# A change to a kernel

A Trainium2 kernel in Tile for eight cores. Each change is traced through the code before it is run; then its result is given, and at the end why.

## The inputs

From the reference program:

~~~python
kernel_name = 'mk_xattn_seq_d1_seqx_r2_07db13'
_drawn_inputs = setup_float32
def setup_float32(seed: int=0):
    np.random.seed(seed)
    _w = jnp.asarray
    def _rec_inputs():
        import jax
        import jax.numpy as jnp
        _rk = jax.random.key(0)
        x = -7.109e-05 + 0.9999 * jax.random.normal(jax.random.fold_in(_rk, 1), (8, 224, 512), jnp.float32)
        _lenS = 224 - jax.random.randint(jax.random.fold_in(_rk, 7), (8,), 0, max(1, 224 // 4) + 1, jnp.int32)
        _lenS2 = 750 - jax.random.randint(jax.random.fold_in(_rk, 8), (8,), 0, max(1, 750 // 4) + 1, jnp.int32)
        _ctx_1024P = jax.random.normal(jax.random.fold_in(_rk, 11), (8, 16, 512), jnp.float32)
        _ctx_1024c = jax.random.dirichlet(jax.random.fold_in(_rk, 511), 0.3 * jnp.ones((16,), jnp.float32), (8, 750))
        _ctx_1024t = jnp.einsum('bsk,bkd->bsd', _ctx_1024c, _ctx_1024P)
        _ctx_1024t = _ctx_1024t * jax.lax.rsqrt(jnp.mean(jnp.square(_ctx_1024t)) + 1e-12) * 0.953939
        ctx_1024 = -5.72187e-05 + 0.999849 * (_ctx_1024t + 0.3 * jax.random.normal(jax.random.fold_in(_rk, 611), (8, 750, 512), jnp.float32))
        return (x, ctx_1024)
    x, ctx_1024 = _rec_inputs()
    def _L0_xattn_setup():
        import jax, jax.numpy as jnp
        import numpy as np
        TOPK = 10
        NUM_HEADS = 16
        key = jax.random.key(0)
        ks = jax.random.split(key, 8)
        B, N, S, D = (32, 1024, 1024, 512)
        sc = 1.0 / np.sqrt(D)
        return {'base_hidden': jax.random.normal(ks[0], (B, N, D), jnp.float32), 'scaffold_hidden': jax.random.normal(ks[1], (B, S, D), jnp.float32), 'in_proj_w': jax.random.normal(ks[2], (3 * D, D), jnp.float32) * sc, 'in_proj_b': jax.random.normal(ks[3], (3 * D,), jnp.float32) * 0.02, 'out_w': jax.random.normal(ks[4], (D, D), jnp.float32) * sc, 'out_b': jax.random.normal(ks[5], (D,), jnp.float32) * 0.02, 'score_w': jax.random.normal(ks[6], (1, D), jnp.float32) * sc, 'score_b': jax.random.normal(ks[7], (1,), jnp.float32) * 0.02}
    _L0_xattn_all = _L0_xattn_setup()
    _L0_xattn_in = {k: v for k, v in _L0_xattn_all.items() if k in ('in_proj_w', 'in_proj_b', 'out_w', 'out_b', 'score_w', 'score_b')}
    del _L0_xattn_all
    return {'x': x, 'ctx_1024': ctx_1024, 'L0_xattn_in_proj_w': _L0_xattn_in['in_proj_w'], 'L0_xattn_in_proj_b': _L0_xattn_in['in_proj_b'], 'L0_xattn_out_w': _L0_xattn_in['out_w'], 'L0_xattn_out_b': _L0_xattn_in['out_b'], 'L0_xattn_score_w': _L0_xattn_in['score_w'], 'L0_xattn_score_b': _L0_xattn_in['score_b']}
def setup_float32(seed=0):
    import zlib
    import numpy as np
    out = dict(_drawn_inputs(seed))
    spreads = {}
    factors = {'L0_xattn_in_proj_b': 8.0, 'L0_xattn_out_b': 8.0}
    for name, (base, spread) in spreads.items():
        noise = np.random.default_rng([zlib.crc32(name.encode()), seed]).standard_normal(out[name].shape)
        drawn = base * np.exp(spread * noise) if base else spread * noise
        out[name] = jnp.asarray(drawn.astype(out[name].dtype))
    for name, factor in factors.items():
        out[name] = (out[name] * factor).astype(out[name].dtype)
    return out
def setup_inputs():
    return {k: jnp.asarray(v).astype(jnp.bfloat16) for k, v in setup_float32(0).items()}
~~~

## The kernel

This version passes the check below.

~~~python
import numpy as np
import concourse.bass as bass
import concourse.tile as tile
from concourse import mybir
BF = mybir.dt.bfloat16
F32 = mybir.dt.float32
I32 = mybir.dt.int32
U32 = mybir.dt.uint32
ALU = mybir.AluOpType
ACTF = mybir.ActivationFunctionType
AX = mybir.AxisListType
B, N, D, S, H, DH, K = 8, 224, 512, 750, 16, 32, 10
NT = 112
KC = [128] * 5 + [110]
def input_shard_spec():
    return {"ctx_1024": (("core_a", "core_b", "hbm"), None, None)}
def kernel(tc, ins, outs):
    nc = tc.nc
    x, ctx = ins["x"], ins["ctx_1024"]
    w_in, b_in = ins["L0_xattn_in_proj_w"], ins["L0_xattn_in_proj_b"]
    w_out, b_out = ins["L0_xattn_out_w"], ins["L0_xattn_out_b"]
    w_sc = ins["L0_xattn_score_w"]
    out = outs[0]
    scale = 1.0 / np.sqrt(np.float32(DH))
    pid = nc.sync.partition_id()
    with tc.sbuf_pool(name="sb", bufs=1) as sb, tc.psum_pool(name="tp", bufs=2) as tp, tc.psum_pool(
        name="mm", bufs=2
    ) as mm, tc.psum_pool(name="lg", bufs=2) as lg:
        x_sb = sb.tile([NT, 2, D], BF, name="x_sb")
        nc.sync.dma_start(
            out=x_sb[:], in_=x[bass.ds(pid, 1), :, :].rearrange("b (t p) d -> p (b t) d", p=NT)
        )
        ws_row = sb.tile([1, D], BF, name="ws_row")
        nc.scalar.dma_start(out=ws_row[:], in_=w_sc[:, :])
        bin_row = sb.tile([1, 3 * D], BF, name="bin_row")
        nc.scalar.dma_start(out=bin_row[:], in_=b_in[:].rearrange("(o d) -> o d", o=1))
        bo_row = sb.tile([1, D], BF, name="bo_row")
        nc.scalar.dma_start(out=bo_row[:], in_=b_out[:].rearrange("(o d) -> o d", o=1))
        wq_sb = sb.tile([128, 4, D], BF, name="wq_sb")
        nc.scalar.dma_start(out=wq_sb[:], in_=w_in[0:D, :].rearrange("(c p) d -> p c d", p=128))
        c_sb = sb.tile([128, 6, D], BF, name="c_sb")
        nc.sync.dma_start(
            out=c_sb[:, 0:5, :], in_=ctx[0, 0:640, :].rearrange("(c p) d -> p c d", p=128)
        )
        nc.sync.dma_start(out=c_sb[:110, 5, :], in_=ctx[0, 640:750, :])
        wk_sb = sb.tile([128, 4, D], BF, name="wk_sb")
        nc.scalar.dma_start(out=wk_sb[:], in_=w_in[D : 2 * D, :].rearrange("(c p) d -> p c d", p=128))
        wv_sb = sb.tile([128, 4, D], BF, name="wv_sb")
        nc.scalar.dma_start(out=wv_sb[:], in_=w_in[2 * D :, :].rearrange("(c p) d -> p c d", p=128))
        wo_sb = sb.tile([128, 4, D], BF, name="wo_sb")
        nc.scalar.dma_start(out=wo_sb[:], in_=w_out[:, :].rearrange("(c p) d -> p c d", p=128))
        outf = out[:, :, :].rearrange("b n d -> (b n) d")
        nc.sync.dma_start(out=outf, in_=x[:, :, :].rearrange("b n d -> (b n) d"))
        ident = sb.tile([128, 128], BF, name="ident")
        nc.gpsimd.memset(ident[:], 0.0)
        nc.gpsimd.affine_select(
            out=ident[:], in_=ident[:], compare_op=ALU.not_equal, fill=1.0, base=0,
            pattern=[[-1, 128]], channel_multiplier=1,
        )
        ones = sb.tile([1, 128], BF, name="ones")
        nc.vector.memset(ones[:], 1.0)
        eye = sb.tile([NT, 2, N], F32, name="eye")
        nc.gpsimd.memset(eye[:], 0.0)
        low = sb.tile([NT, 2, N], F32, name="low")
        nc.gpsimd.memset(low[:], 1.0)
        for t in range(2):
            nc.gpsimd.affine_select(
                out=eye[:, t, :], in_=eye[:, t, :], compare_op=ALU.not_equal, fill=1.0, base=t * NT,
                pattern=[[-1, N]], channel_multiplier=1,
            )
            nc.gpsimd.affine_select(
                out=low[:, t, :], in_=low[:, t, :], compare_op=ALU.is_gt, fill=0.0, base=t * NT,
                pattern=[[-1, N]], channel_multiplier=1,
            )
        iota10 = sb.tile([NT, K], F32, name="iota10")
        nc.gpsimd.iota(iota10[:], pattern=[[1, K]], base=0, channel_multiplier=0,
                       allow_small_or_imprecise_dtypes=True)
        rowid = sb.tile([NT, 2], BF, name="rowid")
        nc.gpsimd.iota(rowid[:], pattern=[[NT, 2]], base=0, channel_multiplier=1,
                       allow_small_or_imprecise_dtypes=True)
        boff_i = sb.tile([80, 1], I32, name="boff_i")
        nc.gpsimd.iota(boff_i[:], pattern=[[0, 1]], base=0, channel_multiplier=1)
        boff = sb.tile([80, 1], F32, name="boff")
        nc.gpsimd.memset(boff[:], 0.0)
        for r in range(1, 8):
            step = sb.tile([80, 1], F32, name=f"step{r}")
            nc.gpsimd.memset(step[:], float(N))
            nc.gpsimd.affine_select(
                out=step[:], in_=step[:], compare_op=ALU.is_ge, fill=0.0, base=-10 * r,
                pattern=[[0, 1]], channel_multiplier=1,
            )
            nc.gpsimd.tensor_add(boff[:], boff[:], step[:])
        hm = sb.tile([128, 4, K], F32, name="hm")
        nc.gpsimd.memset(hm[:], 0.0)
        for j in range(4):
            nc.gpsimd.memset(hm[32 * j : 32 * j + 32, j, :], 1.0)
        def transpose_in(dst, src, nch, rows):
            for k in range(nch):
                r = rows[k]
                ps = tp.tile([128, 4, 128], BF, name="tps")
                for c in range(4):
                    nc.tensor.transpose(ps[:, c, :r], src[:r, k, c * 128 : (c + 1) * 128], ident[:r, :r])
                off = sum(rows[:k])
                eng = nc.vector.tensor_copy if k % 2 == 0 else nc.scalar.copy
                eng(dst[:, :, off : off + r], ps[:, :, :r])
        xT = sb.tile([128, 4, N], BF, name="xT")
        transpose_in(xT, x_sb, 2, [NT, NT])
        wrep = sb.tile([128, 4, 128], BF, name="wrep")
        ps = mm.tile([128, 4, 128], F32, name="mmps")
        for c in range(4):
            nc.tensor.matmul(ps[:, c, :], lhsT=ws_row[:, c * 128 : (c + 1) * 128], rhs=ones[:], start=True, stop=True)
        nc.vector.tensor_copy(wrep[:], ps[:])
        srow = mm.tile([128, N], F32, name="mmps")
        for c in range(4):
            nc.tensor.matmul(srow[:], lhsT=wrep[:, c, :], rhs=xT[:, c, :], start=(c == 0), stop=(c == 3))
        sval = sb.tile([NT, 2], F32, name="sval")
        gt = sb.tile([NT, 2], F32, name="gt")
        eq = sb.tile([NT, 2], F32, name="eq")
        rank = sb.tile([NT, 2], F32, name="rank")
        onehot = sb.tile([NT, 2, K], BF, name="onehot")
        for t in range(2):
            junk = sb.tile([NT, N], F32, name=f"junk{t}")
            nc.vector.scalar_tensor_tensor(
                out=junk[:], in0=srow[:NT, :], scalar=1.0, in1=eye[:, t, :], op0=ALU.mult, op1=ALU.mult,
                accum_out=sval[:, t : t + 1],
            )
            junk2 = sb.tile([NT, N], F32, name=f"junk2{t}")
            nc.vector.tensor_scalar(
                out=junk2[:], in0=srow[:NT, :], scalar1=sval[:, t : t + 1], scalar2=0.0, op0=ALU.is_gt, op1=ALU.add,
                accum_out=gt[:, t : t + 1],
            )
            junk3 = sb.tile([NT, N], F32, name=f"junk3{t}")
            nc.vector.scalar_tensor_tensor(
                out=junk3[:], in0=srow[:NT, :], scalar=sval[:, t : t + 1], in1=low[:, t, :], op0=ALU.is_equal,
                op1=ALU.mult, accum_out=eq[:, t : t + 1],
            )
        nc.vector.tensor_add(rank[:], gt[:], eq[:])
        for t in range(2):
            nc.vector.tensor_scalar(
                out=onehot[:, t, :], in0=iota10[:], scalar1=rank[:, t : t + 1], scalar2=None, op0=ALU.is_equal,
            )
        ips = mm.tile([K, 1], F32, name="mmps")
        for t in range(2):
            nc.tensor.matmul(ips[:], lhsT=onehot[:, t, :], rhs=rowid[:, t : t + 1], start=(t == 0), stop=(t == 1))
        idx_mine = sb.tile([K, 1], F32, name="idx_mine")
        nc.vector.tensor_copy(idx_mine[:], ips[:])
        wqT = sb.tile([128, 4, D], BF, name="wqT")
        transpose_in(wqT, wq_sb, 4, [128] * 4)
        qall = sb.tile([NT, 2, D], BF, name="qall")
        for t in range(2):
            ps = mm.tile([NT, D], F32, name="mmps")
            nc.tensor.matmul(ps[:], lhsT=ones[:, :NT], rhs=bin_row[:, 0:D], start=True, stop=False)
            for c in range(4):
                nc.tensor.matmul(ps[:], lhsT=xT[:, c, t * NT : (t + 1) * NT], rhs=wqT[:, c, :], start=False, stop=(c == 3))
            nc.scalar.copy(qall[:, t, :], ps[:])
        cT = sb.tile([128, 4, S], BF, name="cT")
        transpose_in(cT, c_sb, 6, KC)
        qps = mm.tile([128, 4, K], F32, name="mmps")
        for g in range(4):
            for t in range(2):
                nc.tensor.matmul(qps[:, g, :], lhsT=qall[:, t, g * 128 : (g + 1) * 128], rhs=onehot[:, t, :],
                                 start=(t == 0), stop=(t == 1))
        qbd = sb.tile([128, 4, 4, K], BF, name="qbd")
        for g in range(4):
            nc.vector.tensor_tensor(
                out=qbd[:, g, :, :], in0=qps[:, g, :].unsqueeze(1).to_broadcast([128, 4, K]),
                in1=hm[:], op=ALU.mult,
            )
        qk = sb.tile([128, 4, 160], BF, name="qk")
        for half in range(2):
            ps = mm.tile([128, 2, 160], F32, name="mmps")
            for cc in range(2):
                c = half * 2 + cc
                for g in range(4):
                    nc.tensor.matmul(ps[:, cc, g * 40 : (g + 1) * 40], lhsT=wk_sb[:, g, c * 128 : (c + 1) * 128],
                                     rhs=qbd[:, g, :, :], start=True, stop=True)
            (nc.vector.tensor_copy if half == 0 else nc.scalar.copy)(qk[:, half * 2 : half * 2 + 2, :], ps[:])
        wvT = sb.tile([128, 4, D], BF, name="wvT")
        transpose_in(wvT, wv_sb, 4, [128] * 4)
        woT = sb.tile([128, 4, D], BF, name="woT")
        transpose_in(woT, wo_sb, 4, [128] * 4)
        pT = sb.tile([128, 6, 160], BF, name="pT")
        for h in range(2):
            L = lg.tile([80, 2, 512], F32, name="L")
            Lf = L[:].rearrange("p a b -> p (a b)")
            for (lo, n) in ((0, 512), (512, 238)):
                for c in range(4):
                    nc.tensor.matmul(Lf[:, lo : lo + n], lhsT=qk[:, c, h * 80 : (h + 1) * 80], rhs=cT[:, c, lo : lo + n],
                                     start=(c == 0), stop=(c == 3))
            mx = sb.tile([80, 1], F32, name=f"mx{h}")
            nc.vector.tensor_reduce(out=mx[:], in_=Lf[:, 0:S], axis=AX.X, op=ALU.max)
            nmx = sb.tile([80, 1], F32, name=f"nmx{h}")
            nc.vector.tensor_scalar_mul(nmx[:], mx[:], -float(scale))
            P = sb.tile([80, S], BF, name=f"P{h}")
            den = sb.tile([80, 1], F32, name=f"den{h}")
            nc.scalar.activation(P[:], Lf[:, 0:S], ACTF.Exp, bias=nmx[:], scale=float(scale), accum_out=den[:])
            rden = sb.tile([80, 1], F32, name=f"rden{h}")
            nc.vector.reciprocal(rden[:], den[:])
            dg = sb.tile([80, 80], BF, name=f"dg{h}")
            nc.vector.tensor_scalar(out=dg[:], in0=ident[:80, :80], scalar1=rden[:], scalar2=None, op0=ALU.mult)
            ps = mm.tile([128, 6, 80], F32, name="mmps")
            for k in range(6):
                r = KC[k]
                nc.tensor.matmul(ps[:r, k, :], lhsT=P[:, k * 128 : k * 128 + r], rhs=dg[:], start=True, stop=True)
            nc.vector.tensor_copy(pT[:, 0:5, h * 80 : (h + 1) * 80], ps[:, 0:5, :])
            nc.scalar.copy(pT[:110, 5, h * 80 : (h + 1) * 80], ps[:110, 5, :])
        uT = sb.tile([128, 4, 160], BF, name="uT")
        for half in range(2):
            ps = mm.tile([128, 2, 160], F32, name="mmps")
            for cc in range(2):
                c = half * 2 + cc
                for k in range(6):
                    r = KC[k]
                    nc.tensor.matmul(ps[:, cc, :], lhsT=c_sb[:r, k, c * 128 : (c + 1) * 128], rhs=pT[:r, k, :],
                                     start=(k == 0), stop=(k == 5))
            (nc.vector.tensor_copy if half == 0 else nc.scalar.copy)(uT[:, half * 2 : half * 2 + 2, :], ps[:])
        ops = mm.tile([128, 4, 4, K], F32, name="mmps")
        for g in range(4):
            nc.tensor.matmul(ops[:, g, :, :], lhsT=bin_row[:, 2 * D + g * 128 : 2 * D + (g + 1) * 128], rhs=ones[:, :40],
                             start=True, stop=False)
            for c in range(4):
                nc.tensor.matmul(ops[:, g, :, :], lhsT=wvT[:, c, g * 128 : (g + 1) * 128], rhs=uT[:, c, g * 40 : (g + 1) * 40],
                                 start=False, stop=(c == 3))
        oT = sb.tile([128, 4, K], BF, name="oT")
        for j in range(4):
            nc.vector.tensor_copy(oT[32 * j : 32 * j + 32, :, :], ops[32 * j : 32 * j + 32, :, j, :])
        fps = mm.tile([K, D], F32, name="mmps")
        nc.tensor.matmul(fps[:], lhsT=ones[:, :K], rhs=bo_row[:], start=True, stop=False)
        for c in range(4):
            nc.tensor.matmul(fps[:], lhsT=oT[:, c, :], rhs=woT[:, c, :], start=False, stop=(c == 3))
        mine = sb.tile([K, D], BF, name="mine")
        nc.vector.tensor_copy(mine[:], fps[:])
        idx_all = sb.tile([80, 1], F32, name="idx_all")
        rows_all = sb.tile([80, D], BF, name="rows_all")
        with tc.collective(replica_groups=[list(range(8))], shared_outs=[idx_all[:], rows_all[:]], sems=2) as cc:
            i0 = cc.remote_dma_broadcast_einops(idx_all[:], idx_mine[:], remote_sem=cc.sems[0], repeat="R q f -> S (R q) f")
            i1 = cc.remote_dma_broadcast_einops(rows_all[:], mine[:], remote_sem=cc.sems[1], repeat="R q f -> S (R q) f")
            cc.wait_inc(cc.sems[0], i0, acquire=[idx_all[:]])
            cc.wait_inc(cc.sems[1], i1, acquire=[rows_all[:]])
        idx_i = sb.tile([80, 1], U32, name="idx_i")
        nc.vector.tensor_tensor(out=idx_i[:], in0=idx_all[:], in1=boff[:], op=ALU.add)
        nc.gpsimd.indirect_dma_start(
            out=outf, out_offset=bass.IndirectOffsetOnAxis(ap=idx_i[:, :1], axis=0),
            in_=rows_all[:], in_offset=None,
        )
~~~

## The check

Each version is built for the chip and then run in the instruction-level simulator with its race detector on. The run must end, and the outputs must be finite and agree with the reference within bounds. A version can fail by a data race, a semaphore race, a deadlock, NaN or inf, wrong values, a read of memory that it has not written, or a refusal by the build. The simulator fills memory that was never written with NaN and refuses most reads of bytes that still belong to an earlier tile. Tile gives a tile its slot at its first write; tiles of one tag take their slots in the order in which the code first writes them, while other ready work may be reordered; a deadlock over slots is found when the kernel is built.

## Change 1, to the kernel above

~~~diff
--- before.py
+++ after.py
@@ -4,16 +4,19 @@
 from concourse import mybir
 BF = mybir.dt.bfloat16
 F32 = mybir.dt.float32
-I32 = mybir.dt.int32
 U32 = mybir.dt.uint32
 ALU = mybir.AluOpType
 ACTF = mybir.ActivationFunctionType
 AX = mybir.AxisListType
+ET = mybir.EngineType
 B, N, D, S, H, DH, K = 8, 224, 512, 750, 16, 32, 10
 NT = 112
 KC = [128] * 5 + [110]
+KOFF = [128 * i for i in range(6)]
+SA = 384
 def input_shard_spec():
-    return {"ctx_1024": (("core_a", "core_b", "hbm"), None, None)}
+    eight = ("core_a", "core_b", "hbm")
+    return {"ctx_1024": (eight, None, None), "L0_xattn_out_w": (("core_a", "core_b"), "hbm")}
 def kernel(tc, ins, outs):
     nc = tc.nc
     x, ctx = ins["x"], ins["ctx_1024"]
@@ -21,225 +24,262 @@
     w_out, b_out = ins["L0_xattn_out_w"], ins["L0_xattn_out_b"]
     w_sc = ins["L0_xattn_score_w"]
     out = outs[0]
-    scale = 1.0 / np.sqrt(np.float32(DH))
-    pid = nc.sync.partition_id()
-    with tc.sbuf_pool(name="sb", bufs=1) as sb, tc.psum_pool(name="tp", bufs=2) as tp, tc.psum_pool(
-        name="mm", bufs=2
-    ) as mm, tc.psum_pool(name="lg", bufs=2) as lg:
+    outf = out[:, :, :].rearrange("b n d -> (b n) d")
+    scale = float(1.0 / np.sqrt(np.float32(DH)))
+    v, a, pe, gp, sp = nc.vector, nc.scalar, nc.tensor, nc.gpsimd, nc.sync
+    with tc.sbuf_pool(name="sb", bufs=1) as sb, tc.psum_pool(name="lg", bufs=2) as lg, tc.psum_pool(
+        name="tp", bufs=2
+    ) as tp, tc.psum_pool(name="mm", bufs=2) as mm, tc.manual_schedule(
+        engines={ET.PE, ET.DVE, ET.Activation, ET.SP, ET.Pool}
+    ):
         x_sb = sb.tile([NT, 2, D], BF, name="x_sb")
-        nc.sync.dma_start(
-            out=x_sb[:], in_=x[bass.ds(pid, 1), :, :].rearrange("b (t p) d -> p (b t) d", p=NT)
-        )
+        wq_sb = sb.tile([128, 4, D], BF, name="wq_sb")
+        wk_sb = sb.tile([128, 4, D], BF, name="wk_sb")
+        wv_sb = sb.tile([128, 256], BF, name="wv_sb")
+        wo_sb = sb.tile([128, 256], BF, name="wo_sb")
+        c_sb = sb.tile([128, 6, D], BF, name="c_sb")
         ws_row = sb.tile([1, D], BF, name="ws_row")
-        nc.scalar.dma_start(out=ws_row[:], in_=w_sc[:, :])
         bin_row = sb.tile([1, 3 * D], BF, name="bin_row")
-        nc.scalar.dma_start(out=bin_row[:], in_=b_in[:].rearrange("(o d) -> o d", o=1))
         bo_row = sb.tile([1, D], BF, name="bo_row")
-        nc.scalar.dma_start(out=bo_row[:], in_=b_out[:].rearrange("(o d) -> o d", o=1))
-        wq_sb = sb.tile([128, 4, D], BF, name="wq_sb")
-        nc.scalar.dma_start(out=wq_sb[:], in_=w_in[0:D, :].rearrange("(c p) d -> p c d", p=128))
-        c_sb = sb.tile([128, 6, D], BF, name="c_sb")
-        nc.sync.dma_start(
-            out=c_sb[:, 0:5, :], in_=ctx[0, 0:640, :].rearrange("(c p) d -> p c d", p=128)
-        )
-        nc.sync.dma_start(out=c_sb[:110, 5, :], in_=ctx[0, 640:750, :])
-        wk_sb = sb.tile([128, 4, D], BF, name="wk_sb")
-        nc.scalar.dma_start(out=wk_sb[:], in_=w_in[D : 2 * D, :].rearrange("(c p) d -> p c d", p=128))
-        wv_sb = sb.tile([128, 4, D], BF, name="wv_sb")
-        nc.scalar.dma_start(out=wv_sb[:], in_=w_in[2 * D :, :].rearrange("(c p) d -> p c d", p=128))
-        wo_sb = sb.tile([128, 4, D], BF, name="wo_sb")
-        nc.scalar.dma_start(out=wo_sb[:], in_=w_out[:, :].rearrange("(c p) d -> p c d", p=128))
-        outf = out[:, :, :].rearrange("b n d -> (b n) d")
-        nc.sync.dma_start(out=outf, in_=x[:, :, :].rearrange("b n d -> (b n) d"))
+        pid_a = a.partition_id()
+        wq_d = w_in[0:D, :].rearrange("(c p) d -> p c d", p=128)
+        wk_d = w_in[D : 2 * D, :].rearrange("(c p) d -> p c d", p=128)
+        c_d = ctx[0, 0:640, :].rearrange("(c p) d -> p c d", p=128)
+        sp.dma_start(out=wq_sb[:, 0:2, :], in_=wq_d[:, 0:2, :])
+        sp.dma_start(out=wq_sb[:, 2:3, :], in_=wq_d[:, 2:3, :])
+        a.dma_start(out=x_sb[:], in_=x[bass.ds(pid_a, 1), :, :].rearrange("b (t p) d -> p (b t) d", p=NT))
+        a.dma_start(out=wv_sb[:], in_=w_in[bass.ds((pid_a // 2) * 128 + 2 * D, 128), bass.ds((pid_a % 2) * 256, 256)])
+        sp.dma_start(out=wq_sb[:, 3:4, :], in_=wq_d[:, 3:4, :])
+        sp.dma_start(out=wo_sb[:], in_=w_out[:, :])
+        sp.dma_start(out=c_sb[:, 0:2, :], in_=c_d[:, 0:2, :])
+        sp.dma_start(out=c_sb[:, 2:5, :], in_=c_d[:, 2:5, :])
+        sp.dma_start(out=wk_sb[:], in_=wk_d)
+        sp.dma_start(out=c_sb[:110, 5, :], in_=ctx[0, 640:750, :])
+        pid_s = sp.partition_id()
+        sp.dma_start(out=outf, in_=x[:, :, :].rearrange("b n d -> (b n) d"), cond=(pid_s == 0))
+        zt = sb.tile([128, 512], BF, name="zt")
+        v.memset(zt[:], 0.0)
         ident = sb.tile([128, 128], BF, name="ident")
-        nc.gpsimd.memset(ident[:], 0.0)
-        nc.gpsimd.affine_select(
-            out=ident[:], in_=ident[:], compare_op=ALU.not_equal, fill=1.0, base=0,
-            pattern=[[-1, 128]], channel_multiplier=1,
-        )
+        v.memset(ident[:], 0.0)
         ones = sb.tile([1, 128], BF, name="ones")
-        nc.vector.memset(ones[:], 1.0)
-        eye = sb.tile([NT, 2, N], F32, name="eye")
-        nc.gpsimd.memset(eye[:], 0.0)
-        low = sb.tile([NT, 2, N], F32, name="low")
-        nc.gpsimd.memset(low[:], 1.0)
-        for t in range(2):
-            nc.gpsimd.affine_select(
-                out=eye[:, t, :], in_=eye[:, t, :], compare_op=ALU.not_equal, fill=1.0, base=t * NT,
-                pattern=[[-1, N]], channel_multiplier=1,
-            )
-            nc.gpsimd.affine_select(
-                out=low[:, t, :], in_=low[:, t, :], compare_op=ALU.is_gt, fill=0.0, base=t * NT,
-                pattern=[[-1, N]], channel_multiplier=1,
-            )
+        v.memset(ones[:], 1.0)
+        onesb = sb.tile([128, 128], BF, name="onesb")
+        v.memset(onesb[:], 1.0)
+        thr = sb.tile([NT, 2, N], F32, name="thr")
+        v.memset(thr[:], -1e-37)
+        seg = sb.tile([80, 7], F32, name="seg")
+        v.memset(seg[:], float(N))
+        hm = sb.tile([128, 4, K], F32, name="hm")
+        v.memset(hm[:], 0.0)
+        for j in range(4):
+            v.memset(hm[32 * j : 32 * j + 32, j, :], scale)
+        gp.affine_select(out=ident[:], in_=ident[:], compare_op=ALU.not_equal, fill=1.0, base=0,
+                         pattern=[[-1, 128]], channel_multiplier=1)
+        gp.dma_start(out=ws_row[:], in_=w_sc[:, :])
+        gp.dma_start(out=bin_row[:], in_=b_in[:].rearrange("(o d) -> o d", o=1))
+        for t in range(2):
+            gp.affine_select(out=thr[:, t, :], in_=thr[:, t, :], compare_op=ALU.is_gt, fill=0.0, base=t * NT,
+                             pattern=[[-1, N]], channel_multiplier=1)
         iota10 = sb.tile([NT, K], F32, name="iota10")
-        nc.gpsimd.iota(iota10[:], pattern=[[1, K]], base=0, channel_multiplier=0,
-                       allow_small_or_imprecise_dtypes=True)
+        gp.iota(iota10[:], pattern=[[1, K]], base=0, channel_multiplier=0, allow_small_or_imprecise_dtypes=True)
         rowid = sb.tile([NT, 2], BF, name="rowid")
-        nc.gpsimd.iota(rowid[:], pattern=[[NT, 2]], base=0, channel_multiplier=1,
-                       allow_small_or_imprecise_dtypes=True)
-        boff_i = sb.tile([80, 1], I32, name="boff_i")
-        nc.gpsimd.iota(boff_i[:], pattern=[[0, 1]], base=0, channel_multiplier=1)
-        boff = sb.tile([80, 1], F32, name="boff")
-        nc.gpsimd.memset(boff[:], 0.0)
-        for r in range(1, 8):
-            step = sb.tile([80, 1], F32, name=f"step{r}")
-            nc.gpsimd.memset(step[:], float(N))
-            nc.gpsimd.affine_select(
-                out=step[:], in_=step[:], compare_op=ALU.is_ge, fill=0.0, base=-10 * r,
-                pattern=[[0, 1]], channel_multiplier=1,
-            )
-            nc.gpsimd.tensor_add(boff[:], boff[:], step[:])
-        hm = sb.tile([128, 4, K], F32, name="hm")
-        nc.gpsimd.memset(hm[:], 0.0)
-        for j in range(4):
-            nc.gpsimd.memset(hm[32 * j : 32 * j + 32, j, :], 1.0)
-        def transpose_in(dst, src, nch, rows):
-            for k in range(nch):
-                r = rows[k]
-                ps = tp.tile([128, 4, 128], BF, name="tps")
-                for c in range(4):
-                    nc.tensor.transpose(ps[:, c, :r], src[:r, k, c * 128 : (c + 1) * 128], ident[:r, :r])
-                off = sum(rows[:k])
-                eng = nc.vector.tensor_copy if k % 2 == 0 else nc.scalar.copy
-                eng(dst[:, :, off : off + r], ps[:, :, :r])
+        gp.iota(rowid[:], pattern=[[NT, 2]], base=0, channel_multiplier=1, allow_small_or_imprecise_dtypes=True)
+        gp.dma_start(out=bo_row[:], in_=b_out[:].rearrange("(o d) -> o d", o=1))
+        gp.affine_select(out=seg[:], in_=seg[:], compare_op=ALU.is_ge, fill=0.0, base=-10,
+                         pattern=[[-10, 7]], channel_multiplier=1)
+        warm = lg.tile([128, 512], F32, name="warm", tag="L")
+        def dummy(n, width=512):
+            for _ in range(n):
+                pe.matmul(warm[:, :width], lhsT=zt[:, 0:128], rhs=zt[:, :width], start=True, stop=True)
+        def t_group(src, k, r, pool=None, tag="tps"):
+            ps = (pool or tp).tile([128, 4, 128], BF, name="tps", tag=tag)
+            for c in range(4):
+                pe.transpose(ps[:, c, :r], src[:r, k, c * 128 : (c + 1) * 128], ident[:r, :r])
+            return ps
+        vcopy, acopy = v.tensor_copy, a.copy
+        wqT = sb.tile([128, 4, D], BF, name="wqT")
         xT = sb.tile([128, 4, N], BF, name="xT")
-        transpose_in(xT, x_sb, 2, [NT, NT])
+        cT = sb.tile([128, 4, S], BF, name="cT")
+        dummy(3)
+        ps0 = t_group(wq_sb, 0, 128)
+        acopy(wqT[:, :, 0:128], ps0[:])
+        ps1 = t_group(wq_sb, 1, 128)
+        acopy(wqT[:, :, 128:256], ps1[:])
         wrep = sb.tile([128, 4, 128], BF, name="wrep")
-        ps = mm.tile([128, 4, 128], F32, name="mmps")
+        wps = mm.tile([128, 4, 128], F32, name="mmps", tag="mm")
         for c in range(4):
-            nc.tensor.matmul(ps[:, c, :], lhsT=ws_row[:, c * 128 : (c + 1) * 128], rhs=ones[:], start=True, stop=True)
-        nc.vector.tensor_copy(wrep[:], ps[:])
-        srow = mm.tile([128, N], F32, name="mmps")
+            pe.matmul(wps[:, c, :], lhsT=ws_row[:, c * 128 : (c + 1) * 128], rhs=ones[:], start=True, stop=True)
+        vcopy(wrep[:], wps[:])
+        ps = t_group(wq_sb, 2, 128)
+        acopy(wqT[:, :, 256:384], ps[:])
+        px0 = t_group(x_sb, 0, NT, lg, "L")
+        px1 = t_group(x_sb, 1, NT)
+        vcopy(xT[:, :, 0:NT], px0[:, :, :NT])
+        acopy(xT[:, :, NT:N], px1[:, :, :NT])
+        ps = t_group(wq_sb, 3, 128)
+        srow = mm.tile([NT, N], F32, name="srow", tag="mm")
         for c in range(4):
-            nc.tensor.matmul(srow[:], lhsT=wrep[:, c, :], rhs=xT[:, c, :], start=(c == 0), stop=(c == 3))
+            pe.matmul(srow[:], lhsT=wrep[:, c, :NT], rhs=xT[:, c, :], start=(c == 0), stop=(c == 3))
+        acopy(wqT[:, :, 384:512], ps[:])
         sval = sb.tile([NT, 2], F32, name="sval")
-        gt = sb.tile([NT, 2], F32, name="gt")
-        eq = sb.tile([NT, 2], F32, name="eq")
         rank = sb.tile([NT, 2], F32, name="rank")
         onehot = sb.tile([NT, 2, K], BF, name="onehot")
         for t in range(2):
-            junk = sb.tile([NT, N], F32, name=f"junk{t}")
-            nc.vector.scalar_tensor_tensor(
-                out=junk[:], in0=srow[:NT, :], scalar=1.0, in1=eye[:, t, :], op0=ALU.mult, op1=ALU.mult,
-                accum_out=sval[:, t : t + 1],
-            )
-            junk2 = sb.tile([NT, N], F32, name=f"junk2{t}")
-            nc.vector.tensor_scalar(
-                out=junk2[:], in0=srow[:NT, :], scalar1=sval[:, t : t + 1], scalar2=0.0, op0=ALU.is_gt, op1=ALU.add,
-                accum_out=gt[:, t : t + 1],
-            )
-            junk3 = sb.tile([NT, N], F32, name=f"junk3{t}")
-            nc.vector.scalar_tensor_tensor(
-                out=junk3[:], in0=srow[:NT, :], scalar=sval[:, t : t + 1], in1=low[:, t, :], op0=ALU.is_equal,
-                op1=ALU.mult, accum_out=eq[:, t : t + 1],
-            )
-        nc.vector.tensor_add(rank[:], gt[:], eq[:])
-        for t in range(2):
-            nc.vector.tensor_scalar(
-                out=onehot[:, t, :], in0=iota10[:], scalar1=rank[:, t : t + 1], scalar2=None, op0=ALU.is_equal,
-            )
-        ips = mm.tile([K, 1], F32, name="mmps")
-        for t in range(2):
-            nc.tensor.matmul(ips[:], lhsT=onehot[:, t, :], rhs=rowid[:, t : t + 1], start=(t == 0), stop=(t == 1))
+            junk = sb.tile([NT, NT], F32, name=f"junk{t}")
+            v.scalar_tensor_tensor(out=junk[:], in0=srow[:, t * NT : (t + 1) * NT], scalar=1.0, in1=ident[:NT, :NT],
+                                   op0=ALU.mult, op1=ALU.mult, accum_out=sval[:, t : t + 1])
+        for t in range(2):
+            junk = sb.tile([NT, N], F32, name=f"junkb{t}")
+            v.scalar_tensor_tensor(out=junk[:], in0=srow[:], scalar=sval[:, t : t + 1], in1=thr[:, t, :],
+                                   op0=ALU.subtract, op1=ALU.is_gt, accum_out=rank[:, t : t + 1])
+        for t in range(2):
+            v.tensor_scalar(out=onehot[:, t, :], in0=iota10[:], scalar1=rank[:, t : t + 1], scalar2=None,
+                            op0=ALU.is_equal)
+        wvo = sb.tile([128, 2, 2, 128], BF, name="wvo")
+        ps = tp.tile([128, 2, 2, 128], BF, name="tps", tag="tps")
+        for i, src in enumerate((wv_sb, wo_sb)):
+            for c in range(2):
+                pe.transpose(ps[:, i, c, :], src[:, c * 128 : (c + 1) * 128], ident[:])
+        acopy(wvo[:], ps[:])
+        def c_group(k, eng, pool=None, tag="tps"):
+            r = KC[k]
+            ps = t_group(c_sb, k, r, pool, tag)
+            eng(cT[:, :, KOFF[k] : KOFF[k] + r], ps[:, :, :r])
+        c_group(0, acopy)
+        c_group(1, acopy)
+        dummy(2)
+        xs_ps = mm.tile([128, 4, K], F32, name="xs_ps", tag="mm")
+        for c in range(4):
+            for t in range(2):
+                pe.matmul(xs_ps[:, c, :], lhsT=x_sb[:, t, c * 128 : (c + 1) * 128], rhs=onehot[:, t, :],
+                          start=(t == 0), stop=(t == 1))
+        xsT = sb.tile([128, 4, K], BF, name="xsT")
+        vcopy(xsT[:], xs_ps[:])
+        ips = mm.tile([K, 1], F32, name="ips", tag="mm")
+        for t in range(2):
+            pe.matmul(ips[:], lhsT=onehot[:, t, :], rhs=rowid[:, t : t + 1], start=(t == 0), stop=(t == 1))
         idx_mine = sb.tile([K, 1], F32, name="idx_mine")
-        nc.vector.tensor_copy(idx_mine[:], ips[:])
-        wqT = sb.tile([128, 4, D], BF, name="wqT")
-        transpose_in(wqT, wq_sb, 4, [128] * 4)
-        qall = sb.tile([NT, 2, D], BF, name="qall")
-        for t in range(2):
-            ps = mm.tile([NT, D], F32, name="mmps")
-            nc.tensor.matmul(ps[:], lhsT=ones[:, :NT], rhs=bin_row[:, 0:D], start=True, stop=False)
+        vcopy(idx_mine[:], ips[:])
+        qps = mm.tile([128, 4, K], F32, name="qps", tag="mm")
+        for g in range(4):
+            pe.matmul(qps[:, g, :], lhsT=bin_row[:, g * 128 : (g + 1) * 128], rhs=ones[:, :K], start=True, stop=False)
             for c in range(4):
-                nc.tensor.matmul(ps[:], lhsT=xT[:, c, t * NT : (t + 1) * NT], rhs=wqT[:, c, :], start=False, stop=(c == 3))
-            nc.scalar.copy(qall[:, t, :], ps[:])
-        cT = sb.tile([128, 4, S], BF, name="cT")
-        transpose_in(cT, c_sb, 6, KC)
-        qps = mm.tile([128, 4, K], F32, name="mmps")
-        for g in range(4):
-            for t in range(2):
-                nc.tensor.matmul(qps[:, g, :], lhsT=qall[:, t, g * 128 : (g + 1) * 128], rhs=onehot[:, t, :],
-                                 start=(t == 0), stop=(t == 1))
+                pe.matmul(qps[:, g, :], lhsT=wqT[:, c, g * 128 : (g + 1) * 128], rhs=xsT[:, c, :],
+                          start=False, stop=(c == 3))
         qbd = sb.tile([128, 4, 4, K], BF, name="qbd")
-        for g in range(4):
-            nc.vector.tensor_tensor(
-                out=qbd[:, g, :, :], in0=qps[:, g, :].unsqueeze(1).to_broadcast([128, 4, K]),
-                in1=hm[:], op=ALU.mult,
-            )
+        v.tensor_tensor(out=qbd[:], in0=qps[:].unsqueeze(2).to_broadcast([128, 4, 4, K]),
+                        in1=hm[:].unsqueeze(1).to_broadcast([128, 4, 4, K]), op=ALU.mult)
+        c_group(2, acopy)
+        c_group(3, vcopy)
+        c_group(4, acopy)
         qk = sb.tile([128, 4, 160], BF, name="qk")
-        for half in range(2):
-            ps = mm.tile([128, 2, 160], F32, name="mmps")
-            for cc in range(2):
-                c = half * 2 + cc
-                for g in range(4):
-                    nc.tensor.matmul(ps[:, cc, g * 40 : (g + 1) * 40], lhsT=wk_sb[:, g, c * 128 : (c + 1) * 128],
-                                     rhs=qbd[:, g, :, :], start=True, stop=True)
-            (nc.vector.tensor_copy if half == 0 else nc.scalar.copy)(qk[:, half * 2 : half * 2 + 2, :], ps[:])
-        wvT = sb.tile([128, 4, D], BF, name="wvT")
-        transpose_in(wvT, wv_sb, 4, [128] * 4)
-        woT = sb.tile([128, 4, D], BF, name="woT")
-        transpose_in(woT, wo_sb, 4, [128] * 4)
-        pT = sb.tile([128, 6, 160], BF, name="pT")
+        for hf in range(2):
+            kps = mm.tile([128, 4, 80], F32, name="kps", tag="mm")
+            for c in range(4):
+                for gg in range(2):
+                    g = 2 * hf + gg
+                    pe.matmul(kps[:, c, gg * 40 : gg * 40 + 40], lhsT=wk_sb[:, g, c * 128 : (c + 1) * 128],
+                              rhs=qbd[:, g, :, :], start=True, stop=True)
+            (vcopy if hf == 0 else acopy)(qk[:, :, hf * 80 : hf * 80 + 80], kps[:])
+        c_group(5, vcopy)
+        P = [sb.tile([80, S], BF, name=f"P{h}") for h in range(2)]
+        den2 = [sb.tile([80, 2], F32, name=f"den2{h}") for h in range(2)]
+        pieces = ((0, SA), (SA, S - SA))
         for h in range(2):
-            L = lg.tile([80, 2, 512], F32, name="L")
-            Lf = L[:].rearrange("p a b -> p (a b)")
-            for (lo, n) in ((0, 512), (512, 238)):
+            L = lg.tile([80, 2, 512], F32, name="L", tag="L")
+            m2 = sb.tile([80, 2], F32, name=f"m2{h}")
+            nmx = sb.tile([80, 1], F32, name=f"nmx{h}")
+            for i, (lo, n) in enumerate(pieces):
                 for c in range(4):
-                    nc.tensor.matmul(Lf[:, lo : lo + n], lhsT=qk[:, c, h * 80 : (h + 1) * 80], rhs=cT[:, c, lo : lo + n],
-                                     start=(c == 0), stop=(c == 3))
-            mx = sb.tile([80, 1], F32, name=f"mx{h}")
-            nc.vector.tensor_reduce(out=mx[:], in_=Lf[:, 0:S], axis=AX.X, op=ALU.max)
-            nmx = sb.tile([80, 1], F32, name=f"nmx{h}")
-            nc.vector.tensor_scalar_mul(nmx[:], mx[:], -float(scale))
-            P = sb.tile([80, S], BF, name=f"P{h}")
-            den = sb.tile([80, 1], F32, name=f"den{h}")
-            nc.scalar.activation(P[:], Lf[:, 0:S], ACTF.Exp, bias=nmx[:], scale=float(scale), accum_out=den[:])
-            rden = sb.tile([80, 1], F32, name=f"rden{h}")
-            nc.vector.reciprocal(rden[:], den[:])
-            dg = sb.tile([80, 80], BF, name=f"dg{h}")
-            nc.vector.tensor_scalar(out=dg[:], in0=ident[:80, :80], scalar1=rden[:], scalar2=None, op0=ALU.mult)
-            ps = mm.tile([128, 6, 80], F32, name="mmps")
-            for k in range(6):
-                r = KC[k]
-                nc.tensor.matmul(ps[:r, k, :], lhsT=P[:, k * 128 : k * 128 + r], rhs=dg[:], start=True, stop=True)
-            nc.vector.tensor_copy(pT[:, 0:5, h * 80 : (h + 1) * 80], ps[:, 0:5, :])
-            nc.scalar.copy(pT[:110, 5, h * 80 : (h + 1) * 80], ps[:110, 5, :])
-        uT = sb.tile([128, 4, 160], BF, name="uT")
-        for half in range(2):
-            ps = mm.tile([128, 2, 160], F32, name="mmps")
-            for cc in range(2):
-                c = half * 2 + cc
-                for k in range(6):
-                    r = KC[k]
-                    nc.tensor.matmul(ps[:, cc, :], lhsT=c_sb[:r, k, c * 128 : (c + 1) * 128], rhs=pT[:r, k, :],
-                                     start=(k == 0), stop=(k == 5))
-            (nc.vector.tensor_copy if half == 0 else nc.scalar.copy)(uT[:, half * 2 : half * 2 + 2, :], ps[:])
-        ops = mm.tile([128, 4, 4, K], F32, name="mmps")
-        for g in range(4):
-            nc.tensor.matmul(ops[:, g, :, :], lhsT=bin_row[:, 2 * D + g * 128 : 2 * D + (g + 1) * 128], rhs=ones[:, :40],
-                             start=True, stop=False)
-            for c in range(4):
-                nc.tensor.matmul(ops[:, g, :, :], lhsT=wvT[:, c, g * 128 : (g + 1) * 128], rhs=uT[:, c, g * 40 : (g + 1) * 40],
-                                 start=False, stop=(c == 3))
-        oT = sb.tile([128, 4, K], BF, name="oT")
-        for j in range(4):
-            nc.vector.tensor_copy(oT[32 * j : 32 * j + 32, :, :], ops[32 * j : 32 * j + 32, :, j, :])
-        fps = mm.tile([K, D], F32, name="mmps")
-        nc.tensor.matmul(fps[:], lhsT=ones[:, :K], rhs=bo_row[:], start=True, stop=False)
-        for c in range(4):
-            nc.tensor.matmul(fps[:], lhsT=oT[:, c, :], rhs=woT[:, c, :], start=False, stop=(c == 3))
-        mine = sb.tile([K, D], BF, name="mine")
-        nc.vector.tensor_copy(mine[:], fps[:])
+                    pe.matmul(L[:, i, :n], lhsT=qk[:, c, h * 80 : (h + 1) * 80], rhs=cT[:, c, lo : lo + n],
+                              start=(c == 0), stop=(c == 3))
+                v.tensor_reduce(out=m2[:, i : i + 1], in_=L[:, i, :n], axis=AX.X, op=ALU.max)
+            v.tensor_reduce(out=nmx[:], in_=m2[:], axis=AX.X, op=ALU.max, negate=True)
+            for i, (lo, n) in enumerate(pieces):
+                a.activation(P[h][:, lo : lo + n], L[:, i, :n], ACTF.Exp, bias=nmx[:], scale=1.0,
+                             accum_out=den2[h][:, i : i + 1])
         idx_all = sb.tile([80, 1], F32, name="idx_all")
         rows_all = sb.tile([80, D], BF, name="rows_all")
-        with tc.collective(replica_groups=[list(range(8))], shared_outs=[idx_all[:], rows_all[:]], sems=2) as cc:
-            i0 = cc.remote_dma_broadcast_einops(idx_all[:], idx_mine[:], remote_sem=cc.sems[0], repeat="R q f -> S (R q) f")
-            i1 = cc.remote_dma_broadcast_einops(rows_all[:], mine[:], remote_sem=cc.sems[1], repeat="R q f -> S (R q) f")
+        w2T = sb.tile([128, 8, 2, 2, 128], BF, name="w2T")
+        mine = sb.tile([K, D], BF, name="mine")
+        with tc.collective(replica_groups=[list(range(8))], shared_outs=[idx_all[:], rows_all[:], w2T[:]],
+                           sems=3) as cc:
+            i0 = cc.remote_dma_broadcast_einops(idx_all[:], idx_mine[:], remote_sem=cc.sems[0],
+                                                repeat="R q f -> S (R q) f")
+            i1 = cc.remote_dma_broadcast_einops(w2T[:], wvo[:], remote_sem=cc.sems[1],
+                                                repeat="R p i c f -> S p R i c f")
             cc.wait_inc(cc.sems[0], i0, acquire=[idx_all[:]])
-            cc.wait_inc(cc.sems[1], i1, acquire=[rows_all[:]])
-        idx_i = sb.tile([80, 1], U32, name="idx_i")
-        nc.vector.tensor_tensor(out=idx_i[:], in0=idx_all[:], in1=boff[:], op=ALU.add)
-        nc.gpsimd.indirect_dma_start(
-            out=outf, out_offset=bass.IndirectOffsetOnAxis(ap=idx_i[:, :1], axis=0),
-            in_=rows_all[:], in_offset=None,
-        )
+            cc.wait_inc(cc.sems[1], i1, acquire=[w2T[:]])
+            boff = sb.tile([80, 1], F32, name="boff")
+            idx_i = sb.tile([80, 1], U32, name="idx_i")
+            uT = sb.tile([128, 4, 160], BF, name="uT")
+            ops = None
+            for h in range(2):
+                den = sb.tile([80, 1], F32, name=f"den{h}")
+                rden = sb.tile([80, 1], F32, name=f"rden{h}")
+                dg = sb.tile([80, 80], BF, name=f"dg{h}")
+                rB = sb.tile([128, 80], F32, name=f"rB{h}")
+                pT = sb.tile([128, 6, 80], BF, name=f"pT{h}")
+                for i in range(2):
+                    pps = tp.tile([128, 3, 80], BF, name="tps", tag="tps")
+                    for kk in range(3):
+                        k = 3 * i + kk
+                        r = KC[k]
+                        pe.transpose(pps[:r, kk, :], P[h][:, KOFF[k] : KOFF[k] + r], ident[:80, :80])
+                    if i == 0:
+                        vcopy(pT[:, 0:3, :], pps[:])
+                    else:
+                        vcopy(pT[:, 3:5, :], pps[:, 0:2, :])
+                        vcopy(pT[:110, 5, :], pps[:110, 2, :])
+                v.tensor_reduce(out=den[:], in_=den2[h][:], axis=AX.X, op=ALU.add)
+                v.reciprocal(rden[:], den[:])
+                v.tensor_scalar(out=dg[:], in0=ident[:80, :80], scalar1=rden[:], scalar2=None, op0=ALU.mult)
+                rps = tp.tile([128, 80], F32, name="rps", tag="tps")
+                pe.matmul(rps[:], lhsT=onesb[:80, :], rhs=dg[:], start=True, stop=True)
+                acopy(rB[:], rps[:])
+                if h == 0:
+                    ups = mm.tile([128, 4, 80], F32, name="ups", tag="mm")
+                    for c in range(4):
+                        for k in range(6):
+                            r = KC[k]
+                            pe.matmul(ups[:, c, :], lhsT=c_sb[:r, k, c * 128 : (c + 1) * 128], rhs=pT[:r, k, :],
+                                      start=(k == 0), stop=(k == 5))
+                    v.tensor_tensor(out=uT[:, :, 0:80], in0=ups[:], in1=rB[:].unsqueeze(1).to_broadcast([128, 4, 80]),
+                                    op=ALU.mult)
+                else:
+                    u2 = [lg.tile([128, 2, 512], F32, name="u2", tag="L") for _ in range(2)]
+                    for i in range(2):
+                        for c in range(4):
+                            for k in range(3 * i, 3 * i + 3):
+                                r = KC[k]
+                                pe.matmul(u2[c // 2][:, c % 2, 0:80], lhsT=c_sb[:r, k, c * 128 : (c + 1) * 128],
+                                          rhs=pT[:r, k, :], start=(k == 0), stop=(k == 5))
+                    for c in range(4):
+                        v.tensor_tensor(out=uT[:, c, 80:160], in0=u2[c // 2][:, c % 2, 0:80], in1=rB[:], op=ALU.mult)
+                ops = mm.tile([128, 2, 4, K], F32, name="ops", tag="mm")
+                for gg in range(2):
+                    g = 2 * h + gg
+                    pe.matmul(ops[:, gg, :, :], lhsT=bin_row[:, 2 * D + g * 128 : 2 * D + (g + 1) * 128],
+                              rhs=ones[:, :40], start=True, stop=False)
+                    for c in range(4):
+                        pe.matmul(ops[:, gg, :, :], lhsT=w2T[:, 2 * g + c // 2, 0, c % 2, :],
+                                  rhs=uT[:, c, g * 40 : (g + 1) * 40], start=False, stop=(c == 3))
+                oT = sb.tile([128, 2, K], BF, name=f"oT{h}")
+                for j in range(4):
+                    (vcopy if j % 2 == 0 else acopy)(oT[32 * j : 32 * j + 32, :, :], ops[32 * j : 32 * j + 32, :, j, :])
+                if h == 0:
+                    fps = tp.tile([K, 4, 128], F32, name="fps", tag="tps")
+                    pe.matmul(fps[:].rearrange("p a b -> p (a b)"), lhsT=ones[:, :K], rhs=bo_row[:], start=True, stop=False)
+                for gg in range(2):
+                    g = 2 * h + gg
+                    pe.matmul(fps[:], lhsT=oT[:, gg, :], rhs=w2T[:, bass.ds(g // 2, 4, step=2), 1, g % 2, :], start=False, stop=(g == 3))
+            fl = fps[:].rearrange("p a b -> p (a b)")
+            vcopy(mine[:, 0:256], fl[:, 0:256])
+            acopy(mine[:, 256:512], fl[:, 256:512])
+            v.tensor_reduce(out=boff[:], in_=seg[:], axis=AX.X, op=ALU.add)
+            v.tensor_tensor(out=idx_i[:], in0=idx_all[:], in1=boff[:], op=ALU.add)
+            i3 = cc.remote_dma_broadcast_einops(rows_all[:], mine[:], remote_sem=cc.sems[2],
+                                                repeat="R q f -> S (R q) f")
+            cc.wait_inc(cc.sems[2], i3, acquire=[rows_all[:]])
+        gp.indirect_dma_start(out=outf, out_offset=bass.IndirectOffsetOnAxis(ap=idx_i[:, :1], axis=0),
+                              in_=rows_all[:], in_offset=None)
~~~

### Trace

1. The diff, hunk by hunk.
   - Constants and shard spec: `KOFF` and `SA = 384` are added, and `out_w` is sharded to [128, 256].
   - Pools: `lg`, `tp` and `mm` keep two slots each, and `tc.manual_schedule` is added over five engines.
   - Loads: `wv_sb` and `wo_sb` shrink to [128, 256]. The output copy gains `cond=(pid_s == 0)`.
   - Masks: `thr`, `seg`, `onesb` and `zt` are new. `hm` now holds `scale`. `eye`, `low`, `boff_i` and the step loop go.
   - Front: `warm` and `px0` use tag "L". Rank is formed by subtract and compare, and q comes from gathered x rows.
   - Logits: two pieces, each in its own bank, with `negate=True` for the bias.
   - Collective: three semaphores, `w2T` shared, and the attention tail traced inside the block.
   - Tail: P transposes, `rB`, `u2`, per-half `ops`, and a long-lived `fps` in tag "tps".

2. Sharding. Does core R hold the block later indexed as R? The passing `ctx` order and `x[pid]` make the hbm axis least significant, so `out_w` gives rows (R//2)*128 and columns (R%2)*256. `wv_sb` uses `(pid_a // 2) * 128 + 2 * D` and `(pid_a % 2) * 256`. For R=7 that is rows 1408..1535 and columns 256..511, inside [1536, 512]. The two agree.

3. `w2T` indices. `wvo[p,i,c,f]` is W[(R//2)*128+f, (R%2)*256+c*128+p], placed at `w2T[p,R,i,c,f]`. For V, row block g and input chunk c need R = 2g + c//2 and slot c%2. For g=3, c=3 that is R=7, slot 1, as `w2T[:, 2 * g + c // 2, 0, c % 2, :]` has it. For the output, input chunk g needs R = 2e + g//2 over e=0..3. `bass.ds(g // 2, 4, step=2)` gives 0,2,4,6 for g=0 and 1,3,5,7 for g=3. The slice is [128,4,128], matching `fps` [10,4,128].

4. Rank. `thr` keeps -1e-37 where t*112+p-j > 0 and is 0 elsewhere. Earlier columns therefore count s_j - s_i > -1e-37 (ties included), and later ones count strict excess. Is -1e-37 flushed? It is above the smallest normal fp32, 1.18e-38. Is the accumulator a sum when `op1` is a compare? The removed diagonal extraction had `op1=mult` and still needed a sum, so the accumulation is not `op1`. The diagonal block now uses `ident[:NT, :NT]` on columns t*112 onward, which picks s of row t*112+p.

5. q and logits. `xs_ps[:, c, :]` gathers x columns with exact one-hots. `qps` adds the bias and four chunks. Each group ends before the next `start` in that bank, so clearing bits over the bank, as the Trainium skill's PSUM page describes, harms nothing. The mask is `hm` = scale, and Exp has `scale=1.0`, so the scale applies once. `qbd` uses a zero-step broadcast in three free dims, with one input from PSUM and one from SBUF. That meets the one-PSUM-input limit. The max, read as negated, matches the bias -max. Pieces are 384 and 366, total 750, each within 512 columns and its own 2 KiB bank.

6. PSUM budget. `lg` has two slots of 4096 bytes, four banks. `tp` and `mm` have two one-bank slots each (`fps` is 2048 bytes). The total is eight banks, so the space fits.

7. Slots of "L": `warm`, `px0`, L0, L1, u2[0], u2[1]. `warm` lives until `dummy(2)`, which precedes L0 on PE. L0 and L1 are freed by Exp, before the u2 writes can be needed. `u2[c // 2][:, c % 2, 0:80]` puts each c in its own bank, since the middle step is 512 fp32. Four groups are open across i=0 and i=1, but none shares a bank, so `start=(k == 0)` clears no neighbour.

8. Slots of "mm": `wps` A, `srow` B, `xs_ps` A, `ips` B, `qps` A, `kps` B and A, `ups` B, then `ops` A and B. Every earlier holder's reader is ahead of the next writer in program order. `ips` waits for the rank reads of `srow`, which are already needed by `onehot`.

9. Slots of "tps", the suspicious one. Front: `ps0` A, `ps1` B, wq2 A, `px1` B, wq3 A. ACT copies wq2, then `xT`, then wq3, in that order, while `srow` waits only for `xT`. No cycle. Tail, h=0: pps A, pps B, `rps` A, `fps` B. `fps` stays open until h=1 ends. Then h=1: pps takes A. Does the second pps wait on `fps`? Strict rotation would make a PE cycle. Slots are allocated from the free pool, so A is reused once `vcopy(pT[:, 0:3, :], pps[:])` finishes, and `rps` takes A again. DVE reaches those copies without needing anything later on PE. No deadlock follows.

10. Tail values. Transposes write pps rows :r; k=5 is read only on :110, and `c_sb[:110, 5, :]` likewise. `rB` is 1/den per column through `dg` and `onesb`, bf16-rounded as in the old `dg`. `uT` columns 0..79 feed g=0,1 and 80..159 feed g=2,3. `oT` copies alternate between VectorE and ScalarE on different quadrants, which the Trainium skill's PSUM page allows. The two final `fl` reads share bank and quadrant, where Tile serializes the pair.

11. Collective. `idx_mine` and `wvo` are written before `i0` and `i1`. `idx_all` and `w2T` are read only after their `acquire`. `mine` is complete before `i3`, and `rows_all` is acquired before the scatter. Can one wait be met by different broadcasts? Each has its own semaphore, `cc.sems[0]` to `[2]`. Every core runs the same sequence, and each send depends only on sends already made, so there is no cross-core cycle. All SBUF tiles have distinct tags, so an early remote write finds no other tile's bytes.

12. `seg` keeps 224 where p >= 10+10i, so p=79 sums to 7*224 = 1568 and p=9 to 0. The row offsets are right.

13. `cond=(pid_s == 0)`. Cores 1 to 7 skip the x copy and scatter rows only. Core 0 copies everything and then scatters all 80 rows, an order Tile sets through `outf`. Its output is complete. How outputs of the other cores are collected is not in the printed lines, so no failure is shown here, but risk remains.

14. Weighing. No certain fault was found. The riskiest new access is the long-lived `fps` beside the h=1 "tps" tiles, closed by free-pool reuse after `vcopy(pT[:, 0:3, :], pps[:])`. Next come the conditional copy and computing within the collective. The forecast is a pass.

Verdict before the run: it passes the check (chance of passing: 77 in 100).

### Result

The version passed the check.

## Why change 1 passed

A near version read memory that it had not written, or went out of bounds:

~~~text
concourse.bass_interp.WorkerFailure: Worker process crashed during simulation: 2 (exit code 1), 3 (exit code 1), 4 (exit code 1), 5 (exit code 1), 6 (exit code 1), 7 (exit code 1), 8 (exit code 1)
Worker 2 raised concourse.bass_interp.OOBError: RegAP byte_offset=4294967294 out of bounds for memref out with byte size max_offset=1835008
(The other workers' errors are in this exception's `raised`, and on stderr.)
~~~

From that version to this one:

~~~diff
--- before.py
+++ after.py
@@ -57,5 +57,5 @@
         sp.dma_start(out=c_sb[:110, 5, :], in_=ctx[0, 640:750, :])
         pid_s = sp.partition_id()
-        sp.dma_start(out=nc.ap_or_oob(outf, pid_s == 0), in_=x[:, :, :].rearrange("b n d -> (b n) d"))
+        sp.dma_start(out=outf, in_=x[:, :, :].rearrange("b n d -> (b n) d"), cond=(pid_s == 0))
         zt = sb.tile([128, 512], BF, name="zt")
         v.memset(zt[:], 0.0)
~~~

The place closest to breaking is the copy of `x` into the output, which this version gives to one core where the earlier passing kernel had every core perform it. The version keeps `out=outf` as an ordinary destination and puts the core test in `cond=(pid_s == 0)`. Core 0 copies all 8 × 224 × 512 bf16 values, 1835008 bytes, and the other seven skip the transfer.

The near version differs only there: it wrote `out=nc.ap_or_oob(outf, pid_s == 0)`. Its message names workers 2 to 8, seven of the eight, and worker 2's error is `RegAP byte_offset=4294967294` for memref `out`, whose `max_offset=1835008`. The offset is 2^32 - 2, so where the test is false the address itself was driven out of range, and the simulator refused the access instead of dropping it. That workers 2 to 8 are the cores with `pid_s` not 0 is likely; the message gives no core ids. The rule comes from the message: as the near version wrote it, this copy may not carry an out-of-range address as its way of being skipped.

The later scatter stays ordered: it writes `outf` from `rows_all`, and `cc.wait_inc(cc.sems[2], i3, acquire=[rows_all[:]])` makes this core's later reads of `rows_all`, the scatter among them, wait until every core's rows have landed. Its indices in `idx_i` come from `idx_all`, acquired likewise, plus offsets of 0 to 1568.

On a chip. No chip run of this version is shown, and a pass in the simulator leaves that open.

The trace in hindsight. The forecast was right. Step 13 decided it: it took the conditional copy as a skip on seven cores, and the near run shows the other form of that line failing.
Step 7's "L0 and L1 are freed by Exp, before the u2 writes can be needed" holds: the h=1 transposes read `P[1]`, which the last Exp reads of `L` produce, and in the code's order on PE they precede the u2 matmuls.
Step 9's "Slots are allocated from the free pool" is borne out by the build, which found no deadlock over `fps` beside the second pps. Step 9 leaves out that `srow` also reads `wrep`, whose copy needs nothing later on PE.
Step 13 rested on unprinted output collection; the pass settles that for the check.

To carry over. When a DRAM write is restricted to one core, check whether the other cores skip the transfer by a condition or issue it with an out-of-range address, which the simulator refused here on a plain copy.
